# A change to a kernel

A Trainium2 kernel in raw Bass for eight cores. Each change is traced through the code before it is run; then its result is given, and at the end why.

## The inputs

From the reference program:

~~~python
kernel_name = 'mk_seq_postln_d1_jaxref_1024_97fcf8'
~~~

The reference program's inputs, by name, type and shape, before any split over the cores:

~~~text
L0_attn_x: float32 [16, 4096, 1024]
L0_attn_W_in: float32 [2048, 1024]
L0_attn_W_state: float32 [128, 1024]
L0_attn_W_dt: float32 [128, 1024]
L0_attn_b_dt: float32 [128]
L0_attn_A_log: float32 [128]
L0_attn_W_C: float32 [1024, 128]
L0_attn_D: float32 [1024]
L0_attn_W_out: float32 [1024, 1024]
L0_ffn_w1: float32 [4096, 1024]
L0_ffn_b1: float32 [4096]
L0_ffn_w2: float32 [1024, 4096]
L0_ffn_b2: float32 [1024]
~~~

## The kernel

This version passes the check below. Parts that the changes do not touch are left out, as marked.

~~~python
import contextlib
import numpy as np
import concourse.bass as bass
import concourse.mybir as mybir
from concourse.bass_utils import run_bass_kernel_spmd
F32 = mybir.dt.float32
BF16 = mybir.dt.bfloat16
F16 = mybir.dt.float16
AF = mybir.ActivationFunctionType
ALU = mybir.AluOpType
D = 1024
DC = 8
NST = 128
HID = 4096
L = 4096
NTOK = 2 * L
TA = 512
NT = NTOK // TA
NBLK = NTOK // 128
NS = NTOK // 1024
NG = 16
NB = NS * NG
NC = NTOK // 256
RES = 6
FOFF = 1536.0
EPS = 1e-5
DT_MAX = 10.0
DT_V = float(np.log(np.expm1(DT_MAX)))
RATE_EPS = 1e-4
SLOT = 7168
B3 = 4 * (NT - 2)
def ring(b):
    return (b % 3, b // 3) if b < B3 else (b % 2, (B3 + 2 - b % 2) // 3 + (b - B3) // 2)
def stored(n, i):
    return 16 * sum(1 for b in range(n) if ring(b)[0] == i)
def storedq(n, i):
    return 16 * sum(1 for b in range(8, n) if ring(b)[0] == i)
def prior(b):
    return max([c for c in range(b) if ring(c)[0] == ring(b)[0]], default=-1)
def regrouped(s):
    return 256 * ((s + 1) // 2)
A11, A12, A22, S1, S2, S3, S4 = range(7)
B11, B21, B22, T1, T2, T3, T4 = range(7)
def build_nc():
    nc = bass.Bass("TRN2", target_bir_lowering=False)
    xfm = nc.dram_tensor("xfm", [NT, 128, DC, TA], F32, kind="ExternalInput").ap()
    xtm = nc.dram_tensor("xtm", [NTOK, D], F32, kind="ExternalInput").ap()
    wu_d = nc.dram_tensor("wu_d", [128, DC, D], F32, kind="ExternalInput").ap()
    wsd_d = nc.dram_tensor("wsd_d", [128, DC, 256], F32, kind="ExternalInput").ap()
    wg_d = nc.dram_tensor("wg_d", [2, 128, DC, 512], F32, kind="ExternalInput").ap()
    wc_d = nc.dram_tensor("wc_d", [NST, D], F32, kind="ExternalInput").ap()
    wo_d = nc.dram_tensor("wo_d", [128, DC, D], F32, kind="ExternalInput").ap()
    w1_d = nc.dram_tensor("w1_d", [NG, 128, 4, 512], F32, kind="ExternalInput").ap()
    w2_d = nc.dram_tensor("w2_d", [2 * NG, 128, 4, 256], F32, kind="ExternalInput").ap()
    vecs = nc.dram_tensor("vecs", [128, 64], F32, kind="ExternalInput").ap()
    out_d = nc.dram_tensor("out_d", [NTOK, D], F32, kind="ExternalOutput").ap()
    x1s = nc.dram_tensor("x1s", [NTOK, D], BF16, kind="Internal").ap()
    xqs = nc.dram_tensor("xqs", [NTOK, D], F16, kind="Internal").ap()
    w1s = nc.dram_tensor("w1s", [NG, 128, 7 * 512], F16, kind="Internal").ap()
    w2s = nc.dram_tensor("w2s", [2 * NG, 128, 7 * 256], F16, kind="Internal").ap()
    xq0 = nc.dram_tensor("xq0", [128, 2, DC, TA], F16, kind="Internal").ap()
    hqs = nc.dram_tensor("hqs", [NC, 128, NG, 512], F16, kind="Internal").ap()
    b2s = nc.dram_tensor("b2s", [128, 8], BF16, kind="Internal").ap()
    CONST = 16512
    W = CONST + 1312
    ACT0 = W + NG * SLOT
    TOP = 229344
    def sb(name, shape, dtype, at):
        n = 1
        for s in shape[1:]:
            n *= s
        n *= 4 if dtype == F32 else 2
        assert at % 32 == 0 and at + n <= TOP, (name, at, n)
        return nc.alloc_sbuf_tensor_at(name, shape, dtype, offset=at)
# ... lines 75 to 96 left out
    n16 = sb("n16", [128, 2, 4], F32, CONST + 1056)
    w1w = [sb(f"w1w{g}", [128, 7, 4, 128], F16, W + g * SLOT) for g in range(NG)]
    w2w = [sb(f"w2w{p}", [128, 2, 7, 256], F16, W + p * SLOT) for p in range(NG)]
    SL = W + RES * SLOT
# ... lines 101 to 131 left out
    snc = sb("snc", [128, 512], F32, ACT0 + 71680)
    hqt = [sb(f"hqt{i}", [128, 4, 2, 256], F16, ACT0 + 73728 + i * 4096) for i in range(3)]
    w2f = sb("w2f", [128, 4, 256], F32, ACT0 + 86016)
    w2o = sb("w2o", [128, 8, 256], F16, ACT0 + 90112)
    hr = [sb(f"hr{i}", [128, NG, 2, 256], F16, ACT0 + i * 32768) for i in range(2)]
# ... lines 137 to 144 left out
    def halves(bank):
        return bank.rearrange("p (a b) -> p a b", b=256)
    with contextlib.ExitStack() as stk:
        en = stk.enter_context
        ps = [en(nc.psum_tensor(f"ps{i}", [128, 512], F32)) for i in range(8)]
        sem = {}
        for name in (
            "d_vec", "d_wu", "d_wg0", "d_wg1", "d_wc", "d_wo", "d_xb0", "d_xb1", "d_xb2", "d_xt0", "d_xt1", "d_xt2",
            "d_w1", "d_w1s", "d_x1s0", "d_x1s1", "d_x1s2", "d_xqs0", "d_xqs1", "d_xqs2", "d_b2s",
            "m_mm", "bt_mm", "dt_mm", "wo_mm", "g_mm", "y_mm",
            "const", "nrate", "bqa", "bqb", "bq", "m_cp", "vm", "cc", "scan", "hbv", "r1v", "smv", "mnv", "mqv", "varv",
            "nmv", "ln1", "ztv", "zv", "w1c", "w1q", "w1d",
            "rate1", "rate", "ex", "sp", "decv", "sqv", "lnvv", "rsdv", "silu", "t16v", "x1v", "w1a",
            "d_raw0", "d_raw1", "d_rg0", "d_rg1", "d_xq00", "d_xq01", "rk0", "rq0", "tp0", "rs", "tp", "d_hq0", "d_hq1", "d_hq2", "d_w2", "d_w2s",
            "p1", "p2", "p3", "p4", "p5", "p6", "p7",
            "sa", "sb", "sc", "c21", "w2a", "c11", "c12", "c22", "ka", "hqv", "rk", "tc", "w2c", "w2q", "w2t",
            "d_hr0", "d_hr1", "d_x1l", "d_b2r", "d_out0", "d_out1", "d_out2",
            "q1", "q2", "q3", "q4", "q5", "q6", "q7",
            "qa", "qb", "qc", "k11", "k12", "k21", "k22", "sct", "bn2", "ag2", "rc2", "ln2",
            "sd2", "ob", "obd", "xi",
        ):
            sem[name] = en(nc.semaphore(name))
        for g in range(RES, NG):
            sem[f"d_w1r{g}"] = en(nc.semaphore(f"d_w1r{g}"))
        for p in range(NG):
            sem[f"d_w2r{p}"] = en(nc.semaphore(f"d_w2r{p}"))
        block = en(nc.Block())
        @block.tensor
        def _(E):
# ... lines 174 to 192 left out
            for t in range(-1, NT + 1):
# ... lines 194 to 209 left out
                if t == NT - 1:
                    E.wait_ge(sem["zv"], 8 * t)
                    E.wait_ge(sem["hbv"], t + 1)
                    for j in range(DC):
# ... lines 214 to 225 left out
                        else:
                            E.wait_ge(sem["r1v"], 8 * u + j)
                        E.matmul(ps[2 + (16 * u + 9 + 2 * j) % 3][:, :], wc[:, j * 128:(j + 1) * 128],
                                 hb[t % 2][:], start=True, stop=True).then_inc(sem["y_mm"], 1)
                elif t >= 1:
# ... lines 231 to 234 left out
                    for j in range(DC):
                        if j >= 3:
                            E.wait_ge(sem["r1v"], 8 * u + j - 2)
                        elif u < NT - 1:
                            E.wait_ge(sem["ztv"], 8 * u + 6 + j)
                        elif j == 1:
                            E.wait_ge(sem["r1v"], 8 * u)
                        else:
                            E.wait_ge(sem["ztv"], 8 * u + 7 + j // 2)
# ... lines 244 to 249 left out
                if 0 <= t < NT - 1:
                    lag = 3 if t == 0 else 1
                    for e in range(DC + lag):
# ... lines 253 to 259 left out
                        if e >= lag:
# ... lines 261 to 267 left out
                            elif t >= 1:
                                E.wait_ge(sem["r1v"], 8 * u + 6 + y)
                            E.matmul(ps[2 + (16 * t + y) % 3][:, :], wc[:, y * 128:(y + 1) * 128],
                                     hb[t % 2][:], start=True, stop=True).then_inc(sem["y_mm"], 1)
            E.wait_ge(sem["cc"], NT)
            E.wait_ge(sem["silu"], 8 * NT)
            for n in range(NB + 1):
                s, g = n // NG, n % NG
                if n < NB:
                    w, rw, tw = w1w[g], raw[s % 2], tt[s % 2]
                    X, Y, Z = ps[n % 2], ps[6 + n % 2], ps[5 - n % 2]
                    if n == 0:
# ... lines 280 to 282 left out
                    if s == 0 and g >= RES:
                        E.wait_ge(sem[f"d_w1r{g}"], 16)
                    elif s == 0:
                        E.wait_ge(sem["w1d"], 4 * g + 4)
                    if n >= 2:
                        E.wait_ge(sem["c21"], n - 1)
                    for k in range(4):
                        mm = E.matmul(X[:, :], w[:, A11, k, :], rw[:, 0, k, :],
                                      start=(k == 0), stop=False, skip_group_check=True)
                    mm.then_inc(sem["p1"], 1)
                    if n >= 2:
                        E.wait_ge(sem["c11"], n - 1)
# ... lines 295 to 298 left out
                if n >= 1:
                    s0, g0 = (n - 1) // NG, (n - 1) % NG
                    w0, rw0, tw0 = w1w[g0], raw[s0 % 2], tt[s0 % 2]
                    X0, Z0 = ps[(n - 1) % 2], ps[5 - (n - 1) % 2]
                    if g0 == 0:
                        E.wait_ge(sem["tc"], 4 * s0 + 4)
                    E.wait_ge(sem["sc"], n)
                    for k in range(4):
                        mm = E.matmul(X0[:, :], w0[:, A22, k, :], tw0[:, 3, k, :],
                                      start=False, stop=(k == 3), skip_group_check=True)
                    mm.then_inc(sem["p4"], 1)
                if n < NB:
                    if g == 0:
                        E.wait_ge(sem["tc"], 4 * s + 2)
# ... lines 313 to 317 left out
                if n >= 1:
# ... lines 319 to 322 left out
                    mm.then_inc(sem["p3"], 1)
                if n < NB:
                    if n >= 2:
                        E.wait_ge(sem["c12"], n - 1)
                    elif n == 1:
                        E.wait_ge(sem["r1v"], 2 * NBLK - 1)
                    for k in range(4):
                        mm = E.matmul(Z[:, :], w[:, S1, k, :], tw[:, 0, k, :],
# ... lines 331 to 339 left out
            for n in range(NC + 1):
                if n < NC:
                    hw, sw = hr[n % 2], hs[n % 2]
                    X, Y, Z = ps[n % 2], ps[6 + n % 2], ps[5 - n % 2]
# ... lines 344 to 346 left out
                    else:
                        E.wait_ge(sem["c21"], NB - 1 + n)
                    for p in range(NG - 2 if n == 0 else NG):
                        if n == 0:
# ... lines 351 to 368 left out
                if n < NC:
                    if n >= 2:
                        E.wait_ge(sem["k11"], n - 1)
                    else:
                        E.wait_ge(sem["c11"], NB - 1 + n)
                    for p in range(NG):
                        if n == 0 and p == NG - 2:
                            for p1 in range(NG - 2, NG):
                                E.wait_ge(sem[f"d_w2r{p1}"], 32)
                                mm = E.matmul(halves(X), hw[:, p1, 0, 0:128], w2w[p1][:, :, B11, :],
                                              start=False, stop=False, skip_group_check=True)
                            mm.then_inc(sem["q1"], 1)
# ... lines 381 to 391 left out
                    else:
                        E.wait_ge(sem["c12"], NB - 1 + n)
                    for p in range(NG):
                        mm = E.matmul(halves(Z), sw[:, 0, p, :], w2w[p][:, :, T1, :],
# ... lines 396 to 403 left out
        def _(E):
# ... lines 405 to 433 left out
            def round_block(b):
                tb = t16[ring(b)[0]]
                E.wait_ge(sem["t16v"], b + 1)
                E.tensor_scalar(out=tb[:], in0=tb[:], scalar1=FOFF - 128.0, scalar2=FOFF + 127.0,
                                op0=ALU.max, op1=ALU.min).then_inc(sem["rk0"], 1)
                E.wait_ge(sem["rk0"], b + 1)
                E.tensor_scalar(out=tb[:], in0=tb[:], scalar1=FOFF, scalar2=None,
                                op0=ALU.subtract, op1=ALU.bypass).then_inc(sem["rq0"], 1)
                E.wait_ge(sem["rq0"], b + 1)
                E.transpose(ht[b // 4][:, :, b % 4, :], tb.rearrange("p (f j) -> p f j", f=32)
                            ).then_inc(sem["tp0"], 1)
            for t in range(-1, NT + 1):
# ... lines 446 to 461 left out
                g = t - 1
                wd = w1w[g].rearrange("p a k c -> p a (k c)") if 0 <= g < RES else w1o
                for j in range(DC):
                    if 0 <= u < NT:
# ... lines 466 to 473 left out
                        E.scalar_tensor_tensor(out=r1[b % 4][:, eh * 512:(eh + 1) * 512], in0=ps[2 + q % 3][:, :],
                                               scalar=1.0, in1=xt[b % 3][:, eh * 512:(eh + 1) * 512],
                                               op0=ALU.mult, op1=ALU.add,
                                               accum_out=sm[:, u % 2, m, eh:eh + 1]).then_inc(sem["r1v"], 1)
                    if t == NT - 1:
                        i = 8 * t + j
# ... lines 480 to 557 left out
                for e in range(DC + 1):
# ... lines 559 to 576 left out
                    if e == 3 and 0 <= u < NT - 1:
                        E.wait_ge(sem["r1v"], 8 * u + 8)
                        E.tensor_tensor(out=msq[:], in0=sm[:, u % 2, :, 0], in1=sm[:, u % 2, :, 1],
                                        op=ALU.add).then_inc(sem["smv"], 1)
# ... lines 581 to 593 left out
            E.wait_ge(sem["w1d"], 4 * NG)
            for n in range(NB + 1):
                s, g = n // NG, n % NG
                if n < NB:
                    E.wait_ge(sem["sa"], n + 1)
                    E.wait_ge(sem["p2"], n + 1)
                    if n >= 3:
                        E.wait_ge(sem[f"d_hq{n % 3}"], 16 * (n // 3))
                    E.tensor_tensor(out=hqt[n % 3][:, 0:2, 0, :], in0=halves(ps[6 + n % 2]), in1=halves(sna),
                                    op=ALU.add).then_inc(sem["c11"], 1)
                if n == 1:
                    E.wait_ge(sem["r1v"], 2 * NBLK)
                    E.tensor_tensor(out=msq[:], in0=sm[:, 1, :, 0], in1=sm[:, 1, :, 1],
                                    op=ALU.add).then_inc(sem["smv"], 1)
# ... lines 608 to 649 left out
                for i in range(8):
                    if n < NB and s + 1 < NS and g == (9 + i // 2 if s == 0 else 4 + i):
                        if i == 0 and s == 0:
                            E.wait_ge(sem["t16v"], NBLK)
                        elif i == 0:
                            E.wait_ge(sem["p4"], NG * s)
# ... lines 656 to 659 left out
                for i in range(8):
                    if n < NB and s + 1 < NS and g == (4 if s == 0 else 3) + i:
                        if i == 0:
                            E.wait_ge(sem[f"d_raw{(s + 1) % 2}"], 16 * ((s + 1) // 2 + 1))
# ... lines 664 to 666 left out
                for i in range(4):
                    s1 = 1 if n in (NG - 1, NG) else s + 1
                    if n < NB and s1 < NS and n == (NG - 1 + i // 2 if s1 == 1 else NG * s1 - 2 + i // 2):
                        rw, tw = raw[s1 % 2], tt[s1 % 2]
                        E.wait_ge(sem[f"d_rg{s1 % 2}"], regrouped(s1))
# ... lines 672 to 679 left out
                if n >= 1:
                    E.wait_ge(sem["p3"], n)
                    E.tensor_tensor(out=hqt[(n - 1) % 3][:, 2:4, 0, :], in0=halves(ps[5 - (n - 1) % 2]),
                                    in1=halves(snb[(n - 1) % 2]), op=ALU.add).then_inc(sem["c12"], 1)
                    E.wait_ge(sem["c12"], n)
                    E.wait_ge(sem["c21"], n)
                    E.tensor_scalar(out=hqt[(n - 1) % 3][:], in0=hqt[(n - 1) % 3][:], scalar1=FOFF,
                                    scalar2=FOFF + 127.0, op0=ALU.max, op1=ALU.min).then_inc(sem["ka"], 1)
                    E.wait_ge(sem["ka"], n)
                    E.tensor_scalar(out=hqt[(n - 1) % 3][:], in0=hqt[(n - 1) % 3][:], scalar1=FOFF,
                                    scalar2=None, op0=ALU.subtract, op1=ALU.bypass).then_inc(sem["hqv"], 1)
                if n < NB:
                    E.wait_ge(sem["sc"], n + 1)
                    E.wait_ge(sem["p5"], n + 1)
                    E.tensor_tensor(out=hqt[n % 3][:, 2:4, 1, :], in0=halves(ps[5 - n % 2]), in1=halves(snc),
                                    op=ALU.add).then_inc(sem["c22"], 1)
            E.wait_ge(sem["p4"], NG * (NS - 1))
# ... lines 697 to 712 left out
            for n in range(NC + 1):
# ... lines 714 to 787 left out
                if n < NC:
# ... lines 789 to 793 left out
                    if n + 1 < NC:
# ... lines 795 to 797 left out
                        else:
                            E.wait_ge(sem["p4"], NB)
                        E.tensor_tensor(out=sw[:, 0], in0=hw[:, :, 0, 128:256], in1=hw[:, :, 1, 128:256],
                                        op=ALU.add).then_inc(sem["sct"], 1)
# ... lines 802 to 820 left out
        def _(E):
# ... lines 822 to 827 left out
            for t in range(-2, NT + 1):
                a, v = t + 1, t - 2
                for m in range(-1, 4):
# ... lines 831 to 840 left out
                    if v >= 0 and m == -1:
                        E.wait_ge(sem["varv"], v + 1)
                        E.activation(out=lnv[:], in_=var[:], func=AF.Ln,
                                     bias=c_eps[:]).then_inc(sem["lnvv"], 1)
                        E.wait_ge(sem["lnvv"], v + 1)
                        E.activation(out=rsd[:, v % 2, :], in_=lnv[:], func=AF.Exp, scale=-0.5
                                     ).then_inc(sem["rsdv"], 1)
                    elif v >= 0:
                        b = 4 * v + m
                        i, used = ring(b)
                        E.wait_ge(sem["nmv"], v + 1)
                        E.wait_ge(sem[f"d_x1s{i}"], 16 * used)
                        E.activation(out=x1st[i][:], in_=r1[b % 4][:], func=AF.Identity,
                                     scale=rsd[:, v % 2, m:m + 1], bias=nmr[:, v % 2, m:m + 1]
                                     ).then_inc(sem["x1v"], 1)
                        E.wait_ge(sem["ln1"], v + 1)
                        if 0 <= prior(b) < 8:
                            E.wait_ge(sem["tp0"], prior(b) + 1)
                        elif prior(b) >= 8:
                            E.wait_ge(sem[f"d_xqs{i}"], storedq(b, i))
                        E.activation(out=t16[i][:], in_=r1[b % 4][:], func=AF.Identity,
                                     scale=r16[:, v % 2, m:m + 1], bias=n16[:, v % 2, m:m + 1]
                                     ).then_inc(sem["t16v"], 1)
                for e in range(DC):
                    if e >= 0 and t != -1 and max(a, 0) < NT:
                        i = 8 * max(a, 0) + e
                        E.wait_ge(sem["g_mm"], i + 1)
                        if i >= 12:
                            E.wait_ge(sem["ztv"], i - 11)
                        E.activation(out=sg[i % 12][:], in_=ps[5 + i % 3][:, :], func=AF.Silu
                                     ).then_inc(sem["silu"], 1)
                    if 0 <= t - 1 < NT - 1 and e < 4:
                        b = 4 * (t - 1) + e
                        E.wait_ge(sem["r1v"], 2 * b + 2)
                        if b >= 1:
                            E.wait_ge(sem["sqv"], b)
                        E.activation(out=sq[:], in_=r1[b % 4][:], func=AF.Square,
                                     accum_out=ssq[:, (t - 1) % 2, e:e + 1]).then_inc(sem["sqv"], 1)
                    if e == (DC - 1 if t == 0 else 5) and 0 <= t < NT:
                        E.wait_ge(sem["d_w1"], 16 * (t + 1))
                        if t >= 1:
                            E.wait_ge(sem["w1d"], 4 * t)
                        E.activation(out=w1h[:], in_=w1f[:], func=AF.Identity, scale=64.0,
                                     bias=c_off[:]).then_inc(sem["w1a"], 1)
            E.wait_ge(sem["w1d"], 4 * NG)
            E.wait_ge(sem["bq"], 1)
            for n in range(NB + 1):
                s, g, g0 = n // NG, n % NG, (n - 1) % NG
                if n < NB:
                    E.wait_ge(sem["p1"], n + 1)
                    if n >= 1:
                        E.wait_ge(sem["c11"], n)
                    E.activation(out=sna[:], in_=ps[n % 2][:, :], func=AF.Identity,
                                 bias=b1o[:, g:g + 1]).then_inc(sem["sa"], 1)
                    if n < 2:
                        m = 2 * n
                        b = 4 * (NT - 1) + m
                        E.wait_ge(sem["r1v"], 2 * b + 2)
                        E.wait_ge(sem["sqv"], b)
                        E.activation(out=sq[:], in_=r1[b % 4][:], func=AF.Square,
                                     accum_out=ssq[:, 1, m:m + 1]).then_inc(sem["sqv"], 1)
                    if 4 <= n < 8:
                        m = n - 4
                        b = 4 * (NT - 1) + m
                        i, used = ring(b)
                        E.wait_ge(sem["nmv"], NT)
                        E.wait_ge(sem[f"d_x1s{i}"], 16 * used)
                        E.activation(out=x1st[i][:], in_=r1[b % 4][:], func=AF.Identity,
                                     scale=rsd[:, 1, m:m + 1], bias=nmr[:, 1, m:m + 1]).then_inc(sem["x1v"], 1)
                for c in range(8):
                    if n < NB and s + 1 < NS and g == (8 + c // 2 if s == 0 else 3 + c):
                        E.wait_ge(sem["rk"], 8 * s + c + 1)
                        E.activation(out=rawg[(s + 1) % 2][:, c, :], in_=rawg[(s + 1) % 2][:, c, :],
                                     func=AF.Identity, bias=c_sub[:]).then_inc(sem["rs"], 1)
                if n >= 1:
                    E.wait_ge(sem["p4"], n)
                    if n >= 4:
                        E.wait_ge(sem[f"d_hq{(n - 1) % 3}"], 16 * ((n - 1) // 3))
                    if n == 1:
                        E.wait_ge(sem["d_w1s"], 16 * (NG - RES))
                    E.activation(out=hqt[(n - 1) % 3][:, 0:2, 1, :], in_=halves(ps[(n - 1) % 2]),
                                 func=AF.Identity, bias=b1o[:, 16 + g0:17 + g0]).then_inc(sem["c21"], 1)
                if n < NB:
                    E.wait_ge(sem["p6"], n + 1)
                    if n >= 2:
                        E.wait_ge(sem["c12"], n - 1)
                    E.activation(out=snb[n % 2][:], in_=ps[n % 2][:, :], func=AF.Identity,
                                 bias=b1o[:, g:g + 1]).then_inc(sem["sb"], 1)
                    if n < 2:
                        E.wait_ge(sem["r1v"], 2 * b + 4)
                        E.wait_ge(sem["sqv"], b + 1)
                        E.activation(out=sq[:], in_=r1[(b + 1) % 4][:], func=AF.Square,
                                     accum_out=ssq[:, 1, m + 1:m + 2]).then_inc(sem["sqv"], 1)
                    if 4 <= n < 8:
                        E.wait_ge(sem["ln1"], NT)
                        E.wait_ge(sem[f"d_xqs{i}"], storedq(b, i))
                        E.activation(out=t16[i][:], in_=r1[b % 4][:], func=AF.Identity,
                                     scale=r16[:, 1, m:m + 1], bias=n16[:, 1, m:m + 1]).then_inc(sem["t16v"], 1)
                    if n == 2:
                        E.wait_ge(sem["varv"], NT)
                        E.activation(out=lnv[:], in_=var[:], func=AF.Ln,
                                     bias=c_eps[:]).then_inc(sem["lnvv"], 1)
                        E.wait_ge(sem["lnvv"], NT)
                        E.activation(out=rsd[:, 1, :], in_=lnv[:], func=AF.Exp, scale=-0.5
                                     ).then_inc(sem["rsdv"], 1)
                    j = (n - 10) // 3
                    if n >= 10 and (n - 10) % 3 == 0 and j < 2 * NG:
                        E.wait_ge(sem["d_w2"], 16 * (j + 1))
                        if j == 0:
                            E.wait_ge(sem["d_xqs0"], storedq(NBLK, 0))
                            E.wait_ge(sem["d_xqs1"], storedq(NBLK, 1))
                        else:
                            E.wait_ge(sem["d_w2s"], 16 * j)
                        E.activation(out=w2o[:, 0:4, :], in_=w2f[:], func=AF.Identity, scale=64.0,
                                     bias=c_off[:]).then_inc(sem["w2a"], 1)
                    E.wait_ge(sem["p7"], n + 1)
                    if n >= 1:
                        E.wait_ge(sem["c22"], n)
                    E.activation(out=snc[:], in_=ps[n % 2][:, :], func=AF.Identity,
                                 bias=b1o[:, 16 + g:17 + g]).then_inc(sem["sc"], 1)
            for n in range(NC - 1):
                E.wait_ge(sem["ag2"], 2 * n + 2)
                E.activation(out=rsd[:, n % 2, 0:2], in_=mv[:, n % 2, 0:2, 1], func=AF.Sqrt,
                             bias=c_eps[:]).then_inc(sem["sd2"], 1)
                E.wait_ge(sem["ln2"], n + 1)
                for blk in range(2):
                    E.activation(out=r2[n % 3][:, blk, :], in_=r2[n % 3][:, blk, :], func=AF.Identity,
                                 scale=r16[:, n % 2, blk:blk + 1], bias=nmr[:, n % 2, blk:blk + 1]
                                 ).then_inc(sem["ob"], 1)
                E.wait_ge(sem["ob"], 2 * n + 2)
                for q in range(4):
                    E.dma_start(out=out_g[n // 4, n % 4, q], in_=r2[n % 3][q * 32:(q + 1) * 32]
                                ).then_inc(sem[f"d_out{n % 3}"], 16)
            n = NC - 1
            for blk in (1, 0):
                E.wait_ge(sem["ag2"], 2 * NC - blk)
                E.activation(out=rsd[:, n % 2, blk:blk + 1], in_=mv[:, n % 2, blk, 1:2], func=AF.Sqrt,
                             bias=c_eps[:]).then_inc(sem["sd2"], 1)
                E.wait_ge(sem["ln2"], NC + 1 - blk)
                c0 = 512 * (1 - blk)
                E.activation(out=r2[n % 3][:, blk, c0:], in_=r2[n % 3][:, blk, c0:], func=AF.Identity,
                             scale=r16[:, n % 2, blk:blk + 1], bias=nmr[:, n % 2, blk:blk + 1]
                             ).then_inc(sem["ob"], 1)
                E.wait_ge(sem["ob"], 2 * NC - blk)
                if blk == 0:
                    E.wait_ge(sem["obd"], 1)
                for q in range(4):
                    E.dma_start(out=out_g[n // 4, n % 4, q, :, blk, :], in_=r2[n % 3][q * 32:(q + 1) * 32, blk, :]
                                ).then_inc(sem[f"d_out{n % 3}"], 16)
            for i in range(3):
                E.wait_ge(sem[f"d_out{i}"], 64 * ((NC - i + 2) // 3 + (1 if i == n % 3 else 0)))
        @block.gpsimd
        def _(E):
            E.dma_start(out=xb[0][:], in_=xfm[0]).then_inc(sem["d_xb0"], 16)
            for i in range(2):
                E.dma_start(out=wg[:, :, i * 512:(i + 1) * 512], in_=wg_d[i]).then_inc(sem[f"d_wg{i}"], 16)
            E.dma_start(out=wsd[:], in_=wsd_d[:]).then_inc(sem["d_wu"], 16)
            E.dma_start(out=wu[:], in_=wu_d[:]).then_inc(sem["d_wu"], 16)
            E.dma_start(out=xb[1][:], in_=xfm[1]).then_inc(sem["d_xb1"], 16)
            E.dma_start(out=wc[:], in_=wc_d[:]).then_inc(sem["d_wc"], 16)
            E.dma_start(out=wo[:], in_=wo_d[:]).then_inc(sem["d_wo"], 16)
            E.dma_start(out=xb[2][:], in_=xfm[2]).then_inc(sem["d_xb2"], 16)
            for t in range(NT - 3):
                E.wait_ge(sem["zv"], 8 * t + 8)
                E.wait_ge(sem["g_mm"], 8 * t + 8)
                E.wait_ge(sem["bt_mm"], t + 1)
                E.dma_start(out=xb[t % 3][:], in_=xfm[t + 3]).then_inc(sem[f"d_xb{t % 3}"], 16)
            E.wait_ge(sem["y_mm"], 8 * NT)
            E.wait_ge(sem["zv"], 8 * NT)
            E.wait_ge(sem["d_w1s"], 16 * (12 - RES))
            for g in (8, 9, 6, 7, 10, 11, 12, 13, 14, 15):
                if g == 9:
                    E.wait_ge(sem["wo_mm"], 2 * NBLK - 4)
                if g == 6:
                    E.wait_ge(sem["wo_mm"], 2 * NBLK)
                    E.wait_ge(sem["d_w1s"], 16 * (NG - RES))
                if g >= 10:
                    E.wait_ge(sem["p1"], g - 9)
                if g == 10:
                    E.wait_ge(sem["d_x1s2"], stored(NBLK, 2))
                    E.wait_ge(sem["d_xqs2"], storedq(NBLK, 2))
                E.dma_start(out=w1w[g].rearrange("p a k c -> p a (k c)"), in_=w1s[g]
                            ).then_inc(sem[f"d_w1r{g}"], 16)
            for i in range(3):
                E.wait_ge(sem[f"d_x1s{i}"], stored(NBLK, i))
                E.wait_ge(sem[f"d_xqs{i}"], storedq(NBLK, i))
            E.wait_ge(sem["r1v"], 2 * NBLK)
            E.dma_start(out=w2f[:], in_=w2_d[0]).then_inc(sem["d_w2"], 16)
            for n in range(10, NB):
                j = (n - 10) // 3
                if j < 2 * NG and (n - 10) % 3 == 1 and j + 1 < 2 * NG:
                    E.wait_ge(sem["w2a"], j + 1)
                    E.dma_start(out=w2f[:], in_=w2_d[j + 1]).then_inc(sem["d_w2"], 16)
                if j < 2 * NG and (n - 10) % 3 == 2:
                    E.wait_ge(sem["w2t"], 4 * j + 4)
                    E.dma_start(out=w2s[j], in_=w2o[:, 1:8, :].rearrange("p a c -> p (a c)")
                                ).then_inc(sem["d_w2s"], 16)
            E.wait_ge(sem["d_b2r"], 16)
            for n in range(NC):
                E.wait_ge(sem["d_x1l"], 64 * (n + 1))
                if n == 0:
                    E.wait_ge(sem["c12"], NB)
                    E.wait_ge(sem["c22"], NB)
                if n == 1:
                    E.wait_ge(sem["d_hq0"], 16 * ((NB + 2) // 3))
                    E.wait_ge(sem["d_hq1"], 16 * ((NB + 1) // 3))
                if n == 2:
                    E.wait_ge(sem["d_hq2"], 16 * (NB // 3))
                if n >= 3:
                    E.wait_ge(sem[f"d_out{n % 3}"], 64 * (n // 3))
                for blk in range(2):
                    E.tensor_tensor(out=r2[n % 3][:, blk, :], in0=x1l[:, blk, :], in1=b2r[:],
                                    op=ALU.add).then_inc(sem["xi"], 1)
        @block.sync
        def _(E):
            E.dma_start(out=vec[:], in_=vecs[:]).then_inc(sem["d_vec"], 16)
            E.wait_ge(sem["bq"], 2)
            E.dma_start(out=b2s[:], in_=b2b[:]).then_inc(sem["d_b2s"], 16)
            E.wait_ge(sem["d_xb1"], 16)
            for b in range(3):
                E.dma_start(out=xt[b][:], in_=xtm[b * 128:(b + 1) * 128, :]).then_inc(sem[f"d_xt{b}"], 16)
            for t in range(NT + 1):
                u = t - 1
                if t < NT:
                    if t >= 1:
                        E.wait_ge(sem["w1a"], t)
                    E.dma_start(out=w1f[:], in_=w1_d[t]).then_inc(sem["d_w1"], 16)
                for m in range(4):
                    if u >= 1:
                        b = 4 * (u - 1) + m
                        i = ring(b)[0]
                        E.wait_ge(sem["x1v"], b + 1)
                        E.dma_start(out=x1s[b * 128:(b + 1) * 128, :], in_=x1st[i][:]
                                    ).then_inc(sem[f"d_x1s{i}"], 16)
                        if b >= 8:
                            E.wait_ge(sem["t16v"], b + 1)
                            E.dma_start(out=xqs[b * 128:(b + 1) * 128, :], in_=t16[i][:]
                                        ).then_inc(sem[f"d_xqs{i}"], 16)
                    if t in (3, 4):
                        E.wait_ge(sem["tp0"], 4 * (t - 2))
                        c0 = (m % 2) * 256 + (t - 3) * 128
                        for q in range(4):
                            E.dma_start(out=xq0[q * 32:(q + 1) * 32, m // 2, :, c0:c0 + 128],
                                        in_=ht[t - 3][m * 32:(m + 1) * 32].rearrange(
                                            "p (k q) g j -> p q k (g j)", q=4)[:, q]).then_inc(sem[f"d_xq0{t - 3}"], 16)
                    b = 4 * u + m
                    if u >= 0 and b + 3 < NBLK:
                        E.wait_ge(sem["r1v"], 2 * b + 2)
                        E.dma_start(out=xt[b % 3][:], in_=xtm[(b + 3) * 128:(b + 4) * 128, :]
                                    ).then_inc(sem[f"d_xt{b % 3}"], 16)
                if RES <= u < NT:
                    E.wait_ge(sem["w1d"], 4 * t)
                    E.dma_start(out=w1s[u], in_=w1o.rearrange("p a c -> p (a c)")).then_inc(sem["d_w1s"], 16)
                if t == NT - 2:
                    E.wait_ge(sem["g_mm"], 8 * (NT - 1))
                    E.wait_ge(sem["bt_mm"], NT - 1)
                    E.wait_ge(sem["zv"], 8 * (NT - 1))
                    E.wait_ge(sem["d_xq00"], 256)
                    E.wait_ge(sem["d_xq01"], 256)
                    E.dma_start(out=raw[0][:], in_=xq0[:]).then_inc(sem["d_raw0"], 16)
            for n in range(NB + 1):
                s, g = n // NG, n % NG
                if n >= 1:
                    s0, g0 = (n - 1) // NG, (n - 1) % NG
                    E.wait_ge(sem["hqv"], n)
                    E.dma_start(out=hqs[4 * s0:4 * s0 + 4, :, g0, :].rearrange("q p c -> p q c"),
                                in_=hqt[(n - 1) % 3].rearrange("p q a c -> p q (a c)")
                                ).then_inc(sem[f"d_hq{(n - 1) % 3}"], 16)
                if n == 9:
                    E.wait_ge(sem["d_b2s"], 16)
                    E.wait_ge(sem["sqv"], 4 * NT)
                    E.dma_start(out=b2r[:], in_=b2s.rearrange("p j -> (p j)").rearrange("(o e) -> o e", o=1)
                                .broadcast_to([128, D])).then_inc(sem["d_b2r"], 16)
                if 5 <= n < 9:
                    b = 4 * (NT - 1) + n - 5
                    i = ring(b)[0]
                    E.wait_ge(sem["x1v"], b + 1)
                    E.dma_start(out=x1s[b * 128:(b + 1) * 128, :], in_=x1st[i][:]
                                ).then_inc(sem[f"d_x1s{i}"], 16)
                    E.wait_ge(sem["t16v"], b + 1)
                    E.dma_start(out=xqs[b * 128:(b + 1) * 128, :], in_=t16[i][:]
                                ).then_inc(sem[f"d_xqs{i}"], 16)
                if g == 1 and s + 1 < NS:
                    if s >= 1:
                        E.wait_ge(sem["p3"], NG * s)
                    else:
                        E.wait_ge(sem["r1v"], 2 * NBLK)
                        E.wait_ge(sem["zv"], 8 * NT)
                    for i in range(3):
                        E.wait_ge(sem[f"d_xqs{i}"], storedq(8 * (s + 2), i))
                    E.dma_start(out=rawg[(s + 1) % 2], in_=xqs[(s + 1) * 1024:(s + 2) * 1024, :]
                                .rearrange("(g p) e -> p g e", p=128)).then_inc(sem[f"d_raw{(s + 1) % 2}"], 16)
                if s + 1 < NS and g in ((13,) if s == 0 else (12, 13)):
                    E.wait_ge(sem["tp"], 8 * (s + 1))
                    for tb in (range(4) if s == 0 else (0, 1) if g == 12 else (2, 3)):
                        for q in range(4):
                            c0 = (tb % 2) * 256
                            E.dma_start(out=raw[(s + 1) % 2][q * 32:(q + 1) * 32, tb // 2, :, c0:c0 + 256],
                                        in_=ttg[(s + 1) % 2][tb * 32:(tb + 1) * 32].rearrange(
                                            "p (k q) g j -> p q k (g j)", q=4)[:, q]
                                        ).then_inc(sem[f"d_rg{(s + 1) % 2}"], 16)
                if s >= NS - 1 and n >= NG * (NS - 1) + 1:
                    p = n - NG * (NS - 1) - 1
                    if p == 0:
                        E.wait_ge(sem["p3"], NG * (NS - 1))
                        E.wait_ge(sem["d_w2s"], 16 * 2 * NG)
                        for i in range(3):
                            E.wait_ge(sem[f"d_hq{i}"], 16 * ((NB - NG + 2 - i) // 3))
                        E.dma_start(out=hr[0].rearrange("p a h c -> p a (h c)"), in_=hqs[0]
                                    ).then_inc(sem["d_hr0"], 16)
                        for q in range(4):
                            E.dma_start(out=x1l[q * 32:(q + 1) * 32], in_=x1s_g[0, 0, q]
                                        ).then_inc(sem["d_x1l"], 16)
                    E.wait_ge(sem["p3"], n)
                    for q in range(2):
                        E.dma_start(out=w2w[p][:, q].rearrange("p a c -> p (a c)"), in_=w2s[2 * p + q]
                                    ).then_inc(sem[f"d_w2r{p}"], 16)
            for i in range(3):
                E.wait_ge(sem[f"d_hq{i}"], 16 * ((NB + 2 - i) // 3))
            for n in range(1, NC):
                if n >= 2:
                    E.wait_ge(sem["q4"], n - 1)
                    E.wait_ge(sem["sct"], 4 * (n - 1))
                E.dma_start(out=hr[n % 2].rearrange("p a h c -> p a (h c)"), in_=hqs[n]
                            ).then_inc(sem[f"d_hr{n % 2}"], 16)
                E.wait_ge(sem["xi"], 2 * n)
                for q in range(4):
                    E.dma_start(out=x1l[q * 32:(q + 1) * 32], in_=x1s_g[n // 4, n % 4, q]
                                ).then_inc(sem["d_x1l"], 16)
    return nc
_NC_CACHE = {}
def _get_nc():
    if "nc" not in _NC_CACHE:
        _NC_CACHE["nc"] = build_nc()
    return _NC_CACHE["nc"]
def kernel(L0_attn_x, L0_attn_W_in, L0_attn_W_state, L0_attn_W_dt, L0_attn_b_dt,
           L0_attn_A_log, L0_attn_W_C, L0_attn_D, L0_attn_W_out,
           L0_ffn_w1, L0_ffn_b1, L0_ffn_w2, L0_ffn_b2):
    x = np.asarray(L0_attn_x, np.float32)
    B, Lq, Dm = x.shape
    assert (B, Lq, Dm) == (16, L, D)
    def chunks(m):
        return np.ascontiguousarray(m.reshape(-1, 128, m.shape[1]).transpose(1, 0, 2))
    w_in = np.asarray(L0_attn_W_in, np.float32)
    wu = chunks(w_in[:D])
    wgt = chunks(np.ascontiguousarray(w_in[D:].T))
    wgt = np.ascontiguousarray(wgt.reshape(128, DC, 2, 512).transpose(2, 0, 1, 3))
    wsd = chunks(np.concatenate([np.asarray(L0_attn_W_state, np.float32).T,
                                 np.asarray(L0_attn_W_dt, np.float32).T], axis=1))
    wct = np.ascontiguousarray(np.asarray(L0_attn_W_C, np.float32).T)
    wot = chunks(np.ascontiguousarray(np.asarray(L0_attn_W_out, np.float32).T))
    w1t = np.asarray(L0_ffn_w1, np.float32).T.reshape(2, 4, 128, 2, NG, 128)
    quads = [w1t[0, :, :, 0], w1t[1, :, :, 0], w1t[1, :, :, 1], w1t[0, :, :, 1]]
    w1a = np.ascontiguousarray(np.stack([q.transpose(2, 1, 0, 3) for q in quads], axis=2)
                               ).reshape(NG, 128, 4, 512)
    w2t = np.asarray(L0_ffn_w2, np.float32).T.reshape(2, NG, 128, 2, 2, 256)
    quads = [w2t[0, :, :, 1], w2t[0, :, :, 0], w2t[1, :, :, 0], w2t[1, :, :, 1]]
    w2a = np.ascontiguousarray(np.stack([q.transpose(0, 2, 1, 3) for q in quads], axis=3)
                               ).reshape(2 * NG, 128, 4, 256)
    vecs = np.zeros((128, 64), np.float32)
    vecs[:, 0] = np.asarray(L0_attn_b_dt, np.float32)
    vecs[:, 1] = np.asarray(L0_attn_A_log, np.float32)
    vecs[:, 2:10] = np.asarray(L0_attn_D, np.float32).reshape(8, 128).T
    vecs[:, 10:42] = np.asarray(L0_ffn_b1, np.float32).reshape(32, 128).T
    vecs[:, 42:50] = np.asarray(L0_ffn_b2, np.float32).reshape(128, 8)
    nc = _get_nc()
    in_maps = []
    for c in range(8):
        xc = np.ascontiguousarray(x[2 * c:2 * c + 2].reshape(NTOK, D))
        xf = np.ascontiguousarray(xc.reshape(NT, TA, DC, 128).transpose(0, 3, 2, 1))
        in_maps.append({
            "xfm": xf, "xtm": xc, "wu_d": wu, "wsd_d": wsd, "wg_d": wgt, "wc_d": wct, "wo_d": wot,
            "w1_d": w1a, "w2_d": w2a, "vecs": vecs,
        })
    res = run_bass_kernel_spmd(nc, in_maps, core_ids=list(range(8)))
    out = np.empty((16, L, D), np.float32)
    for c in range(8):
        out[2 * c:2 * c + 2] = np.asarray(res.results[c]["out_d"], np.float32).reshape(2, L, D)
    return out
~~~

## The check

Each version is built for the chip and then run in the instruction-level simulator with its race detector on. The run must end, and the outputs must be finite and agree with the reference within bounds. A version can fail by a data race, a semaphore race, a deadlock, NaN or inf, wrong values, a read of memory that it has not written, or a refusal by the build. The simulator fills memory that was never written with NaN and refuses most reads of bytes that still belong to an earlier tile.

## Change 1, to the kernel above

~~~diff
--- before.py
+++ after.py
@@ -1008,25 +1008,39 @@
             E.wait_ge(sem["y_mm"], 8 * NT)
             E.wait_ge(sem["zv"], 8 * NT)
             E.wait_ge(sem["d_w1s"], 16 * (12 - RES))
-            for g in (8, 9, 6, 7, 10, 11, 12, 13, 14, 15):
+            for g in (8, 9, 6, 7):
                 if g == 9:
                     E.wait_ge(sem["wo_mm"], 2 * NBLK - 4)
                 if g == 6:
                     E.wait_ge(sem["wo_mm"], 2 * NBLK)
                     E.wait_ge(sem["d_w1s"], 16 * (NG - RES))
-                if g >= 10:
-                    E.wait_ge(sem["p1"], g - 9)
                 if g == 10:
                     E.wait_ge(sem["d_x1s2"], stored(NBLK, 2))
                     E.wait_ge(sem["d_xqs2"], storedq(NBLK, 2))
                 E.dma_start(out=w1w[g].rearrange("p a k c -> p a (k c)"), in_=w1s[g]
                             ).then_inc(sem[f"d_w1r{g}"], 16)
-            for i in range(3):
-                E.wait_ge(sem[f"d_x1s{i}"], stored(NBLK, i))
-                E.wait_ge(sem[f"d_xqs{i}"], storedq(NBLK, i))
-            E.wait_ge(sem["r1v"], 2 * NBLK)
-            E.dma_start(out=w2f[:], in_=w2_d[0]).then_inc(sem["d_w2"], 16)
-            for n in range(10, NB):
+            for n in range(NB + 1):
+                if n < 6:
+                    if n == 0:
+                        E.wait_ge(sem["d_x1s2"], stored(NBLK, 2))
+                        E.wait_ge(sem["d_xqs2"], stored(NBLK, 2))
+                    E.wait_ge(sem["p1"], n + 1)
+                    E.dma_start(out=w1w[10 + n].rearrange("p a k c -> p a (k c)"), in_=w1s[10 + n]
+                                ).then_inc(sem[f"d_w1r{10 + n}"], 16)
+                if n >= 1:
+                    s0, g0 = (n - 1) // NG, (n - 1) % NG
+                    E.wait_ge(sem["hqv"], n)
+                    E.dma_start(out=hqs[4 * s0:4 * s0 + 4, :, g0, :].rearrange("q p c -> p q c"),
+                                in_=hqt[(n - 1) % 3].rearrange("p q a c -> p q (a c)")
+                                ).then_inc(sem[f"d_hq{(n - 1) % 3}"], 16)
+                if n == 10:
+                    for i in range(3):
+                        E.wait_ge(sem[f"d_x1s{i}"], stored(NBLK, i))
+                        E.wait_ge(sem[f"d_xqs{i}"], storedq(NBLK, i))
+                    E.wait_ge(sem["r1v"], 2 * NBLK)
+                    E.dma_start(out=w2f[:], in_=w2_d[0]).then_inc(sem["d_w2"], 16)
+                if n < 10:
+                    continue
                 j = (n - 10) // 3
                 if j < 2 * NG and (n - 10) % 3 == 1 and j + 1 < 2 * NG:
                     E.wait_ge(sem["w2a"], j + 1)
@@ -1100,12 +1114,6 @@
                     E.dma_start(out=raw[0][:], in_=xq0[:]).then_inc(sem["d_raw0"], 16)
             for n in range(NB + 1):
                 s, g = n // NG, n % NG
-                if n >= 1:
-                    s0, g0 = (n - 1) // NG, (n - 1) % NG
-                    E.wait_ge(sem["hqv"], n)
-                    E.dma_start(out=hqs[4 * s0:4 * s0 + 4, :, g0, :].rearrange("q p c -> p q c"),
-                                in_=hqt[(n - 1) % 3].rearrange("p q a c -> p q (a c)")
-                                ).then_inc(sem[f"d_hq{(n - 1) % 3}"], 16)
                 if n == 9:
                     E.wait_ge(sem["d_b2s"], 16)
                     E.wait_ge(sem["sqv"], 4 * NT)
~~~

### Trace

1. The diff, hunk by hunk.
 - Hunk 1a (gpsimd): the reload loop shrinks from `(8, 9, 6, 7, 10, ..., 15)` to `(8, 9, 6, 7)`. The `p1` wait leaves it; the `if g == 10` lines stay. It touches `w1w[6..9]`, `w1s`, `d_w1r6..9`.
 - Hunk 1b (gpsimd): a new loop `for n in range(NB + 1)`. For `n < 6` it reloads `w1w[10 + n]`, with waits on `d_x1s2`, `d_xqs2` and `p1`. For `n >= 1` it stores `hqt[(n - 1) % 3]` into `hqs` and increments `d_hq{(n - 1) % 3}`. At `n == 10` the `w2f` start block follows, then the old `w2` body for `n >= 10`.
 - Hunk 2 (sync): the `hqs` store with its `hqv` wait leaves the sync loop.

2. Constants: `NTOK = 8192`, `NT = 16`, `NBLK = 64`, `NS = 8`, `NG = 16`, `NB = 128`, `B3 = 4 * 14 = 56`. `ring(b)` gives slot `b % 3` for `b < 56` and slot `b % 2` for b = 56..63, so slot 2 is used only below 56.

3. Hunk 1a. With g in 8, 9, 6, 7 the condition `if g == 10` is never true, so its two waits are dead code. The question is whether the waits that guarded w1w[10] onward were lost. The new loop has at `n == 0`: `E.wait_ge(sem["d_x1s2"], stored(NBLK, 2))` and `E.wait_ge(sem["d_xqs2"], stored(NBLK, 2))`. The first equals the dead line. The second differs: the dead line uses `storedq(NBLK, 2)`. This is taken up in step 5.

4. The `p1` threshold: the old wait was `g - 9` for g >= 10; the new one is `n + 1` with g = 10 + n. For n = 0 both are 1; for n = 5 (g = 15) both are 6. The increments are one per n on the tensor queue, `mm.then_inc(sem["p1"], 1)`. No difference in the count.

5. The `d_xqs2` wait. `stored(64, 2)` counts b in 0..63 with slot 2: 2, 5, 8, ..., 53, which is 18 values, giving 288. `storedq(64, 2)` starts at b = 8: 8, 11, ..., 53, which is 16 values, giving 256. Who increments `d_xqs2`? In sync, the first loop has `if b >= 8:` and then the store of `t16[i]` with `.then_inc(sem[f"d_xqs{i}"], 16)`. Blocks 0..7 do not store to `xqs`; they go through `tp0` and `xq0`, so b = 2 and b = 5 add nothing. In that loop u runs to 15 and b = 4 * (u - 1) + m runs to 59, which covers 8..53 in slot 2: 16 stores, 256. The second site, `5 <= n < 9`, handles b = 60..63, with slots 0, 1, 0, 1, so it adds nothing to slot 2. The total is 256.

6. Could an unseen line add the missing 32? The printed scalar, gpsimd and sync streams hold no other increment of `d_xqs2`; parts of the tensor, vector and scalar streams are left out. The printed wait on the same semaphore elsewhere, in gpsimd at `n == 10`, is `storedq(NBLK, i)`, and the scalar waits use `storedq(b, i)` before reusing a slot. Those thresholds count only the stores with b >= 8, and the source of such a store is `t16`, which sync moves. A value of 288 is thus out of reach: 256 < 288, and gpsimd stays at n = 0 for ever.

7. Consequence of that stall. At gpsimd n = 0 nothing after the wait is issued: no reload of `w1w[10]`, no store of `hqt[0]` into `hqs`. On vector, at n = 3, `E.wait_ge(sem[f"d_hq{n % 3}"], 16 * (n // 3))` needs `d_hq0` at 16. After the change the only increments of `d_hq0` are in the gpsimd loop, at n = 1, behind the stalled wait. Vector stops at n = 3, before `c11` reaches 4.
 Scalar at n = 3 waits `c11` >= 3, which is met, and can continue to n = 4, but there needs `c11` >= 4 before `sna`. So `x1v` for b = 60 is never incremented. Sync at n = 5 waits `x1v` >= 61 and stops. Tensor needs `c21` and `c11` from these engines and stops as well. Every engine ends blocked, and the outputs are never written.

8. Hunk 1b, the rest, as if the wait were met. At gpsimd n = 1 it waits `hqv` >= 1, issued by vector at its n = 1 after block 0, then stores `hqt[0]`; `d_hq0` becomes 16, as vector n = 3 requires. A middle trip: n = 12 stores `hqt[11 % 3]` = `hqt[2]`, then j = 0 and (12 - 10) % 3 = 2, so `w2t` >= 4 is awaited. The lines that produce `w2t` are left out, so the relative position there cannot be settled.
 The last trip: n = 128 stores `hqt[127 % 3]` = `hqt[1]`, and j = 39 exceeds 31, so no `w2` work follows. Counts per slot are 43, 43 and 42, as in the closing waits `16 * ((NB + 2 - i) // 3)`. Operands are SBUF to DRAM, same dtype F16, legal for the software path.

9. Hunk 2. Does the removal of the `hqv` wait let sync run too early? At n = 1 (g = 1) sync now reaches the `rawg[1]` load having waited only for `r1v` >= 128, `zv` >= 128 and `d_xqs`. Before, `hqv` >= 1 also preceded it. The address of `rawg` is in lines left out, so whether some reader or writer of those bytes was ordered only by `hqv` cannot be settled from the printed text. The explicit `r1v` and `zv` waits name the phase-one buffers, which suggests they carry that ordering. At n = 9 the `b2r` load has its own `sqv` >= 64 wait, and sync does not get there in any case, as step 7 shows. The `xqs` reads at n = 1 wait for `storedq(16, i)`, which is met.

10. Does the DMA order on gpsimd matter? The Trainium skill's DMA page says two DMAs on one queue are not ordered by the queue, and that only the full increment means the data has landed. The stores into `hqs` go to disjoint slices and their readers wait on `d_hq`. Nothing there fails before the stall.

11. Weighing. The certain fault is the wait for 288 on a semaphore whose supply is 256; it holds on every schedule, and it holds before any new store on gpsimd takes place. A possible early race on `rawg[1]` is unproved and rests on unseen addresses. The forecast is that the run stops with gpsimd blocked at n = 0 and all the others behind it: a deadlock.

Verdict before the run: it deadlocks (chance of passing: 2 in 100).

### Result

The version deadlocked.

~~~text
DeadlockException: Deadlock detected!
simulate(): machine quiescent with 5 timeline(s) still parked — deadlock:
  Core 0: PL is stuck at I-20402 (EventSemaphore, just before kernel.py:1028): d_xqs2 (Sem119) is 256 and must be >= 288. Everything found on this core that adds to it has run; SP I-21351 (DMACopy, kernel.py:1091) is the last in program order.
  Core 0: SP is stuck at I-21394 (EventSemaphore, just before kernel.py:1126): x1v (Sem159) is 60 and must be >= 61. ACT I-18277 (Activation, kernel.py:908) would add 1, but comes 4 instructions after I-18273, where ACT is stuck; 3 more instructions would add to it.
  Core 0: DVE is stuck at I-13431 (EventSemaphore, just before kernel.py:602): d_hq0 (Sem172) is 0 and must be >= 16. PL I-20408 (DMACopy, kernel.py:1033) would add 16, but comes 6 instructions after I-20402, where PL is stuck; 42 more instructions would add to it.
  Core 0: PE is stuck at I-3289 (EventSemaphore, just before kernel.py:315): sa (Sem184) is 4 and must be >= 5. ACT I-18274 (Activation, kernel.py:893) would add 1, but comes 1 instruction after I-18273, where ACT is stuck; 123 more instructions would add to it.
  Core 0: ACT is stuck at I-18273 (EventSemaphore, just before kernel.py:893): c11 (Sem189) is 3 and must be >= 4. DVE I-13432 (TensorTensor, kernel.py:602) would add 1, but comes 1 instruction after I-13431, where DVE is stuck; 124 more instructions would add to it.
~~~

## Trying a fix

Step 5, with step 6, found this: Core 0's PL stands on d_xqs2 at 256 of 288, because the new n == 0 wait uses stored where only storedq's 16 stores exist; 16 * 16 = 256. The other four stalls follow as step 7 orders them. The threshold must be storedq.

~~~diff
--- before.py
+++ after.py
@@ -1024,5 +1024,5 @@
                     if n == 0:
                         E.wait_ge(sem["d_x1s2"], stored(NBLK, 2))
-                        E.wait_ge(sem["d_xqs2"], stored(NBLK, 2))
+                        E.wait_ge(sem["d_xqs2"], storedq(NBLK, 2))
                     E.wait_ge(sem["p1"], n + 1)
                     E.dma_start(out=w1w[10 + n].rearrange("p a k c -> p a (k c)"), in_=w1s[10 + n]
@@ -1034,5 +1034,5 @@
                                 in_=hqt[(n - 1) % 3].rearrange("p q a c -> p q (a c)")
                                 ).then_inc(sem[f"d_hq{(n - 1) % 3}"], 16)
-                if n == 10:
+                if n == 9:
                     for i in range(3):
                         E.wait_ge(sem[f"d_x1s{i}"], stored(NBLK, i))
@@ -1133,4 +1133,5 @@
                         E.wait_ge(sem["p3"], NG * s)
                     else:
+                        E.wait_ge(sem["hqv"], 1)
                         E.wait_ge(sem["r1v"], 2 * NBLK)
                         E.wait_ge(sem["zv"], 8 * NT)
~~~

The 256 threshold is met, so the stores flow. Starting w2f at n == 9 keeps it from depending on hqv 10, which could close a cycle with unseen vector work; its own waits need only sync's n = 8. The hqv wait restores the old order before the first rawg load, where ACT's d_w1s wait may matter. What remains is a race over unprinted addresses, or a vector wait in left-out lines, neither likely. Chance of passing: 85 in 100.

The patched version passed the check.

The pass confirms that `storedq(NBLK, 2)` cures the fault; no chip run was made. The stores stay on gpsimd. The two other hunks rest on guesses at left-out vector lines and memory addresses, and neither was tested alone. `hqv` >= 1 adds order and gives up some of sync's freedom. The sentence before the patch that the other four stalls follow as step 7 orders them holds for three of them: PE parked on `sa`, which step 7 does not name. The dead `if g == 10` lines could go.

## Why change 1 failed

The rule that decides the case is from the code: a count that no instruction can reach holds its queue for ever, and every later instruction of that queue with it. Before the change, the wait at `g == 10` used the helper that counts only the blocks stored to `xqs`, so it was reachable and still covered every slot 2 store.

A chip would hang too. The Trainium skill's page on debugging hangs lists unsatisfiable semaphore waits as a cause.

The trace in hindsight. Steps 5 and 6 decided it.

Three statements are false. Step 7: "the only increments of `d_hq0` are in the gpsimd loop, at n = 1": there are 43, at n = 1, 4, ..., 127. Step 7: tensor "needs `c21` and `c11`": at n = 4 those waits ask for 3 each, both met; PE parked on `sa`. Step 9: "having waited only for": sync's first loop had also waited on others, such as `w1d` >= 64.

Steps 8 (`w2t`) and 9 (`rawg` addresses) rested on left-out lines. The pass of the patched version shows for the simulator that the `w2t` wait can be met. It does not settle step 9, because that version waits for `hqv` again before the `rawg[1]` load. Step 6's unseen increments are settled by the message.

To carry over. When a wait is moved or rewritten, recount its threshold against the increments of that same semaphore; here the helper for `d_x1s2` counted blocks that never add to `d_xqs2`.
